# A change to a kernel

A Trainium2 kernel in raw Bass. Each change is traced through the code before it is run; then its result is given, and at the end why.

## The inputs

The reference program's inputs, by name, type and shape:

~~~text
x: float32 [50000, 128]
src: int32 [25000]
dst: int32 [25000]
L0_gnn_W1: float32 [128, 256]
L0_gnn_b1: float32 [256]
L0_gnn_W2: float32 [256, 128]
L0_gnn_b2: float32 [128]
L1_gnn_W_msg: float32 [128, 128]
L1_gnn_b_msg: float32 [128]
L1_gnn_W_att: float32 [256, 1]
L1_gnn_b_att: float32 [1]
L1_gnn_W_ih: float32 [384, 128]
L1_gnn_b_ih: float32 [384]
L1_gnn_W_hh: float32 [384, 128]
L1_gnn_b_hh: float32 [384]
L1_gnn_gamma: float32 [128]
L1_gnn_beta: float32 [128]
~~~

## The kernel

This version passes the check below. Parts that the changes do not touch are left out, as marked.

~~~python
from contextlib import ExitStack
import concourse.bass as bass
import numpy as np
from concourse import mybir
N = 50000
E = 25000
D = 128
P = 128
J = 4
GN = J * P
NG = -(-N // GN)
NP = NG * GN
NT = NG * J
TAIL = N - (NG - 1) * GN
U = 4
KEPT = 58
FREE = NG - KEPT
FIRST_COLS = 7 * J
PAIRS = 5
STEPPED = 2
OH_SLOTS = 2
ET = -(-E // P)
BATCHES = ET // (2 * PAIRS)
REST = ET // 2 - BATCHES * PAIRS
EP = ET * P
EL = EP + P
DM = D + 2
FAST_COLS = ((0, 128), (128, 192), (320, 192))
W = len(FAST_COLS)
WT = W * NG
WIDE = 2 * P
BACK = max(at % P for at, n in FAST_COLS)
LATE = NG - 4
GATES_OF_SLOT = [len(range(first, LATE + 2, 4)) for first in (4, 2)]
GATES = sum(GATES_OF_SLOT)
OWN_ROWS = NG - 2
AD_CHUNKS = [min(P, NT - at) for at in range(0, NT, P)]
NOWHERE = 1000.0
PAD_DST = 65535
SKIP = 1 << 20
SURE = 1e30
LN_EPS = 1e-5
BN_EPS = 1e-5
ALU = mybir.AluOpType
ACT = mybir.ActivationFunctionType
AX_X = mybir.AxisListType.X
# ... lines 47 to 51 left out
    def __init__(self, cols, wide, spans, parts, landings):
        self.cols = cols
        self.wide, self.spans, self.parts = wide, spans, parts
        self.landings = landings
    def gathered(self, n, g):
        per_group = 16 * self.landings
        return g.dma(4, self.landings) + per_group * n * groups_of_slot(g.slot(4), 4)
def tiles_of(at, n):
    return range(at // P, -(-(at + n) // P))
SLOW = Mode([(P * j, P) for j in range(J)], P, [(0, P)] * J, [[(j, 0)] for j in range(J)], 1)
FAST = Mode(FAST_COLS, WIDE, [(at - P * tiles_of(at, n)[0], P * len(tiles_of(at, n))) for at, n in FAST_COLS],
            [[(w, P * (j - tiles_of(at, n)[0])) for w, (at, n) in enumerate(FAST_COLS) if j in tiles_of(at, n)] for j in range(J)], W)
class Group:
    def __init__(self, i, c, kept=None, unroll=U):
        self.i, self.c, self.unroll = i, c, unroll
        self.index = i * unroll + c
        self.fixed = isinstance(i, int)
        self.kept = self.index >= FREE if self.fixed else kept
    def slot(self, k):
        return self.c % k
    def done(self):
        return self.i * self.unroll + (self.c + 1)
    def freed(self, k):
        return self.i * self.unroll + (self.c + 1 - k)
    def gate_early(self):
        return self.c % 2 == 0 and not (self.fixed and not 2 <= self.index < LATE + 2)
    def gate(self):
        return self.i * (self.unroll // 2) + self.c // 2
    def gate_slot(self):
        return self.c // 2 % 2
    def gate_dma(self):
        return 16 * (self.i * (self.unroll // 4) + (self.c // 2 - 1) // 2 + 1)
    def gate_dma_freed(self):
        return 16 * (self.i * (self.unroll // 4) + (self.c // 2 - 1) // 2)
    def pairs(self):
        return self.i * (self.unroll // 2) + (self.c + 1) // 2
    def dma(self, k, n=1):
        return self.i * (16 * n * (self.unroll // k)) + 16 * n * (self.c // k + 1)
    def dma_freed(self, k, n=1):
        return self.i * (16 * n * (self.unroll // k)) + 16 * n * (self.c // k)
class Turn(Group):
    def __init__(self, i, c):
        super().__init__(i, c, unroll=8)
        self.turn = self.index
        self.kept = self.turn >= 2 * FREE or c % 2 == 1 if self.fixed else c % 2 == 1
        if self.fixed and self.turn >= 2 * FREE:
            self.index = self.turn
        else:
            self.index = i * 4 + c // 2 + (FREE if self.kept else 0)
    def fetched(self):
        return Group(self.i, self.c // 2, unroll=4)
def groups_of_slot(u, k):
    return len(range(u, NG, k))
def wait_all_dmas(eng, slots, n=1, groups=NG):
    for u, sem in enumerate(slots):
        eng.wait_ge(sem, 16 * n * len(range(u, groups, len(slots))))
def wait(eng, sem, value):
    if isinstance(value, int) and value <= 0:
        return
    eng.wait_ge(sem, value)
def in_register(eng, value):
    return value if isinstance(value, int) else eng.to_reg(value)
def run_pass(eng, step, lag, kept_only=False, unroll=U):
    def at(i, u, kept=None):
        def group_of(stage_lag):
            g = Group(i, u - stage_lag, kept, unroll)
            return None if g.fixed and not (FREE if kept_only else 0) <= g.index < NG else g
        return group_of
    first, border, last = -(-(lag + unroll) // unroll), FREE // unroll, NG // unroll
    if not kept_only:
        for t in range(first * unroll):
            step(at(t // unroll, t % unroll))
        with eng.Fori(first, border) as i:
            for u in range(unroll):
                step(at(i, u, False))
# ... lines 127 to 131 left out
    for t in range(last * unroll, NG + lag):
        step(at(t // unroll, t % unroll))
def run_turns(eng, step, lag):
    def at(i, u):
        def turn_of(stage_lag):
            t = Turn(i, u - stage_lag) if not isinstance(i, int) else Turn(*divmod(i * 8 + u - stage_lag, 8))
            return None if t.fixed and not 0 <= t.turn < NG else t
        return turn_of
    first, last = -(-(lag + 8) // 8), 2 * FREE // 8
    for t in range(first * 8):
        step(at(t // 8, t % 8))
    with eng.Fori(first, last) as i:
        for u in range(8):
            step(at(i, u))
    for t in range(last * 8, NG + lag):
        step(at(t // 8, t % 8))
def build_gnn(nc, x, xT, src, dst, w1, b1, w2, b2, wmsg, bmsg, watt, batt, wih, bih, whh, bhh, gamma, beta, out):
    ctx = ExitStack()
    with ctx:
        def sb(name, shape, dt=F32):
            return ctx.enter_context(nc.sbuf_tensor(name, shape, dt))
        def sem(name):
            return ctx.enter_context(nc.semaphore(name))
        def sems(name, k):
            return [sem(f"{name}{u}") for u in range(k)]
        XP = nc.dram_tensor("XP", [NG, P, J * D], F32).ap()
        G2 = nc.dram_tensor("G2", [NG, P, J * D], F32).ap()
        MT = nc.dram_tensor("MT", [NG, P, J * DM], F32).ap()
        SUM = nc.dram_tensor("SUM", [NG, P, J * D], F32).ap()
        SUMM = nc.dram_tensor("SUMM", [NG, P, J * DM], F32).ap()
        OWN = nc.dram_tensor("OWN", [NG, P, J * D], F32).ap()
        YT = nc.dram_tensor("YT", [NG, P, GN], F32).ap()
        HT = nc.dram_tensor("HT", [FREE, P, GN], F32).ap()
        HN = nc.dram_tensor("HN", [FREE, P, GN], F32).ap()
        HR = nc.dram_tensor("HR", [NG, P, GN], F32).ap()
        AD = nc.dram_tensor("AD", [NG, J, P], F32).ap()
        DQ = nc.dram_tensor("DQ", [NG, J, P], F32).ap()
# ... lines 169 to 175 left out
        def group_of_table(table, g):
            return table[bass.ds(g.index, 1)].rearrange("a p n -> (a p) n")
        def row_of_group(table, g):
            return table[bass.ds(g.index, 1)].rearrange("a j p -> a (j p)").to_broadcast([P, GN])
        bank = [ctx.enter_context(nc.psum_tensor(f"bank{b}", [P, 512], F32)) for b in range(8)]
# ... lines 181 to 183 left out
        after = sb("after", [P, P])
# ... lines 185 to 200 left out
        ROWI = sb("ROWI", [P, WT], I32)
        LOC = sb("LOC", [P, J * NG])
        WD = sb("WD", [P, J * NG])
        DINV = sb("DINV", [P, NT])
        DSQ = sb("DSQ", [P, NT])
        slow_i = sb("slow_i", [P, 1], I32)
        def several(name, n, shape, dt=F32):
            return [sb(f"{name}{u}", shape, dt) for u in range(n)]
        e_src = sb("e_src", [P, ET], I32)
# ... lines 210 to 216 left out
        def two(name, shape, dt=F32):
            return [sb(f"{name}{u}", shape, dt) for u in range(2)]
        st6 = several("st6", 4, [P, J, 6])
        st_s = several("st_s", 4, [P, J])
        st_d = several("st_d", 4, [P, J])
        st_v = several("st_v", 4, [P, J])
        st_q = several("st_q", 4, [P, J])
        st_r = several("st_r", 4, [P, J])
        st_m = several("st_m", 4, [P, J])
        p_s = several("p_s", 4, [P, 2 * J])
        p_d = several("p_d", 4, [P, 2 * J])
        p_v = several("p_v", 4, [P, 2 * J])
        p_q = several("p_q", 4, [P, 2 * J])
        p_r = several("p_r", 4, [P, 2 * J])
        p_m = several("p_m", 4, [P, 2 * J])
        hsum = sb("hsum", [P, NG])
        hsq = sb("hsq", [P, NG])
        bn = sb("bn", [P, 8])
        gath = several("gath", 4, [P, J, DM])
        pst6 = [tile[:].rearrange("p j d -> p (j d)")[:, 0:2 * J * 6].rearrange("p (j s) -> p j s", s=6) for tile in gath]
        onehot = several("onehot", 2, [P, W * WIDE])
        zeros = gath[0][:].rearrange("p j d -> p (j d)")
        e_col, e_same, e_junk = (onehot[0][:, at * P:(at + 1) * P] for at in range(3))
        e_msg, e_tgt = (onehot[0][:, 3 * P + at * DM:3 * P + (at + 1) * DM] for at in range(2))
        e_sum, e_new = (onehot[1][:, at * DM:(at + 1) * DM] for at in range(2))
        keep = sb("keep", [P, KEPT * GN])
        def kept(g, at=0, n=GN):
            return keep[:, bass.ds((g.index - FREE) * GN + at, n)]
        spare = [tile[:].rearrange("p j d -> p (j d)") for tile in gath]
        spare_i = [rows.bitcast(I32) for rows in spare]
        dst_e, src_e = spare_i[0][:, 0:ET], spare_i[0][:, ET:2 * ET]
        hi_i, lo_i = spare_i[1][:, 0:ET], spare_i[1][:, ET:2 * ET]
        hi_f, lo_f = (rows.bitcast(F16)[:, 0:ET].rearrange("p (n b) -> p n b", b=2) for rows in (spare[2], spare[2][:, ET:]))
        deg = spare[3][:, 0:NT]
        win_one, win_q, win_run, win_deg = (tile[:, at:at + W * P].rearrange("p (w e) -> p w e", w=W)
                                            for tile in onehot for at in (0, W * P))
        first_steps = ExitStack()
        def early(name, shape, dt=F32):
            return first_steps.enter_context(nc.sbuf_tensor(name, shape, dt))
# ... lines 256 to 294 left out
        def names(*counts):
            left = iter(pages)
            return [[next(left)[:, 0:GN] for _ in range(n)] for n in counts]
# ... lines 298 to 303 left out
        AD_ALL = DSQ
# ... lines 305 to 307 left out
        o_t, y_late, o_h, y_soon, o_o = names(4, 4, 4, 4, 8)
# ... lines 309 to 334 left out
        a_st = sems("a_st", 4)
        a_oh, a_agg, a_xbs, a_own, a_trc, a_hid, a_relu, a_out, a_gs, a_rs = (
            sem("a_" + k) for k in "oh agg xb own trc hid relu out g r".split())
        a_xin, dq_st = sems("a_xin", 2), sem("dq_st")
        own_st = sems("own_st_in", 4)
        n_in, n_yst, n_mst = own_st, sems("n_yst", 4), sems("mst_ost", 8)
        n_oh, n_agg, n_zz, n_s6, n_sd, n_dq, n_var, n_root, n_rs, n_yy, n_tr, n_trc, n_mm, n_mc, n_adt, n_ad, n_hn, n_hk = (
            sem("n_" + k) for k in "oh agg zz s6 sd dq var root rs yy tr trc mm mc adt ad hn hk".split())
        h_st, ad_st = sems("h_st", 4), sem("ad_st")
        c_iny, c_ina, h_in = sems("c_iny", 4), sems("c_ina", 4), sems("h_in", 4)
        c_sgs, c_oh, c_agg, c_aT, c_pr, c_pz, c_pi, c_rs, c_zs, c_t1, c_t2, c_ns, c_ds, c_zd, c_hh, c_sqs = (
            sem("c_" + k) for k in "sg oh agg aT pr pz pi rs zs t1 t2 ns d zd hh sqs".split())
        n_gp, gr_copied, gr_moved = a_agg, a_gs, a_st[0:2]
        bn_v, bn_r, bn_ok = sem("bn_v"), sem("bn_r"), sem("bn_ok")
        o_iny, o_st = sems("o_iny", 4) + s_st[4:], n_mst
        o_q, o_tr, o_s6, o_sd, o_dq, o_var, o_root, o_rs, o_oo = (sem("o_" + k) for k in "q tr s6 sd dq var root rs oo".split())
        def rows_stored(k):
            return 16 * groups_of_slot(k, 4)
        W_LOADS = 15
        CONSTS = 15
        ROUND = 16 * FREE // 4
        def scaled_in(g):
            return s_all[g.slot(8) if g.kept else g.slot(4)]
        def scaled_st(g):
            return s_st[g.slot(8) if g.kept else g.slot(4)]
        def scaled_freed(g):
            first = FREE + (g.slot(8) - FREE) % 8
            return g.i * 16 - 16 * (first // 8) + (ROUND if g.slot(8) < 4 else 0) if g.kept else g.dma_freed(4)
        def scaled_stored(k):
            return 16 * len(range(FREE + (k - FREE) % 8, NG, 8))
        def wait_scaled_stored(eng):
            for k in range(8):
                eng.wait_ge(s_st[k], (ROUND if k < 4 else 0) + scaled_stored(k))
        def messages_stored(k):
            return 16 * len(range(k, NG, 8))
        def general_clear(sp, n, table, width, stored):
            flag = sp.value_load(slow_i[0:1, 0:1], min_val=0, max_val=1)
            with sp.If(flag > 0):
                stored()
                sp.wait_ge(gen["tables"], 2 + 4 * (n + 1))
                with sp.Fori(0, NG) as g:
                    sp.dma_start(table[bass.ds(g, 1)].rearrange("a p n -> (a p) n"), zeros[:, 0:J * width])\
                      .then_inc(gen["clear"], 16)
            stored()
# ... lines 379 to 400 left out
        def general_act(act, n):
            flag = act.value_load(slow_i[0:1, 0:1], min_val=0, max_val=1)
            with act.If(flag > 0):
                q = gen
                with act.Fori(0, ET) as t:
                    act.wait_ge(q["msg"], t + 1)
                    nc.scalar.activation(e_att[:, 1:2], e_att[:, 0:1], ACT.Sigmoid).then_inc(q["att"], 1)
        def general_tensor(pe, n, width, free=lambda: None):
            flag = pe.value_load(slow_i[0:1, 0:1], min_val=0, max_val=1)
            q = gen
            with pe.If(flag > 0):
                free()
                with pe.Fori(0, ET) as t:
                    pe.wait_ge(q["idx"], t + (n * ET + 1))
                    nc.tensor.transpose(bank[5][:, 0:P], e_col[:], ident[:]).then_inc(q["colT"], 1)
                    pe.wait_ge(q["same"], t + (n * ET + 1))
                    nc.tensor.matmul(bank[6][:, 0:width], e_same[:], e_msg[:, 0:width], start=True, stop=True).then_inc(q["prod"], 1)
# ... lines 418 to 459 left out
        def _(sp):
# ... lines 461 to 475 left out
            with sp.Fori(0, KEPT // 2) as i:
                for u in range(2):
                    sp.dma_start(keep[:, bass.ds(i * (2 * GN) + u * GN, GN)],
                                 x[bass.ds(i * 2 + (FREE + u), 1)].rearrange("a p n -> (a p) n")).then_inc(kept_in, 16)
            def scale(group_of):
                if (g := group_of(0)) and not g.kept:
                    k = g.slot(4)
                    if not (g.fixed and g.index < 4):
                        wait(sp, s_done, g.freed(4))
                        sp.dma_start(s_x[k], group_of_table(x, g)).then_inc(x_in[k], 16)
                if g := group_of(3):
                    done, half = in_register(sp, g.done()), in_register(sp, g.done() - FREE)
                    wait(sp, s_done, done)
                    if g.kept:
                        wait(sp, s_half, half)
                    sp.dma_start(group_of_table(XP, g), scaled_in(g)).then_inc(scaled_st(g), 16)
            run_pass(sp, scale, 3, unroll=8)
# ... lines 493 to 511 left out
            def conv_stored():
                wait_all_dmas(sp, a_st)
                wait_all_dmas(sp, own_st)
# ... lines 515 to 536 left out
            def gate_store(g):
                wait(sp, gr_copied, NG + g.gate())
                sp.dma_start(group_of_table(HR, g), n_gr[g.gate_slot()]).then_inc(gr_moved[g.gate_slot()], 16)
# ... lines 540 to 549 left out
            def stored():
                for k in range(2):
                    sp.wait_ge(gr_moved[k], rows_stored(k) + 16 * GATES_OF_SLOT[k])
                wait_all_dmas(sp, n_yst)
                wait_all_dmas(sp, n_mst)
                sp.wait_ge(ad_st, 32)
                wait_all_dmas(sp, h_st, 1, FREE)
# ... lines 557 to 562 left out
            def gru(group_of):
# ... lines 564 to 571 left out
                if g := group_of(2):
                    k = g.slot(4)
                    wait(sp, c_ds, g.freed(4))
                    wait(sp, c_pz, g.freed(4))
                    if not (g.fixed and g.index < 2):
                        sp.dma_start(c_y[k], group_of_table(YT, g)).then_inc(c_iny[k], 16)
                    if not g.kept:
                        wait(sp, c_t1, g.freed(4))
                        sp.dma_start(c_hn[k], group_of_table(HN, g)).then_inc(h_in[k], 16)
                if (g := group_of(7)) and not g.kept:
                    k = g.slot(4)
                    wait(sp, c_hh, g.done())
# ... lines 584 to 587 left out
            def final(turn_of):
                if g := turn_of(0):
                    k = g.slot(8)
                    if g.fixed and g.turn == 4:
                        sp.wait_ge(c_sgs, NG)
                    wait(sp, o_tr, g.freed(8))
                    if not g.kept:
                        sp.dma_start(o_h[k // 2], group_of_table(HT, g)).then_inc(h_in[k // 2], 16)
                    sp.dma_start(o_y[k], group_of_table(YT, g)).then_inc(o_iny[k], 16)
                if g := turn_of(14):
                    k = g.slot(8)
                    wait(sp, o_oo, g.done())
                    sp.dma_start(group_of_table(out, g), o_o[k]).then_inc(o_st[k], 16)
            run_turns(sp, final, 14)
            for k in range(8):
                sp.wait_ge(o_st[k], 2 * messages_stored(k))
        @block.gpsimd
        def _(pool):
            exact = dict(allow_small_or_imprecise_dtypes=True)
            nc.gpsimd.iota(col_h[:], [[1, NT], [0, 2]], base=0, channel_multiplier=0, **exact).then_inc(consts, 1)
            nc.gpsimd.iota(col_s[:], [[1, NT + 1]], base=-1, channel_multiplier=0, **exact).then_inc(consts, 1)
# ... lines 609 to 662 left out
            def scaled_rows_stored():
                wait_scaled_stored(pool)
            def conv_rows_stored():
                wait_all_dmas(pool, a_st)
                pool.wait_ge(a_agg, NG)
            def norm_rows_stored():
                wait_all_dmas(pool, n_yst)
                wait_all_dmas(pool, n_mst)
                pool.wait_ge(n_agg, NG)
# ... lines 672 to 689 left out
        def _(act):
# ... lines 691 to 703 left out
            act.wait_ge(dinv_ready, 1)
            def scale(group_of):
                if g := group_of(0):
                    if g.fixed and g.index == 1:
# ... lines 708 to 746 left out
            def norm(group_of):
# ... lines 748 to 750 left out
                if g := group_of(2):
                    k = g.slot(4)
                    wait(act, n_var, g.done())
                    nc.scalar.activation(st_q[k][:], st_v[k][:], ACT.Sqrt, bias=eps_sb[:, 0:1], scale=1.0 / D).then_inc(n_root, 1)
                if (g := group_of(3)) and not (g.fixed and g.index >= OWN_ROWS):
                    k = g.slot(4)
# ... lines 757 to 768 left out
            def hidden(g):
                k = g.slot(4)
                wait(act, n_hn, g.done())
                if not g.kept:
                    wait(act, h_st[k], g.dma_freed(4))
                nc.scalar.activation(kept(g) if g.kept else n_h[k], bank[6 + g.gate_slot()][:], ACT.Copy).then_inc(n_hk, 1)
                if g.gate_early() and not (g.fixed and g.index >= LATE):
                    reset_gate(g)
            def reset_gate(g):
                k = g.gate_slot()
                wait(act, n_gp, NG + g.gate())
                wait(act, gr_moved[k], rows_stored(k) + g.gate_dma_freed())
                nc.scalar.activation(n_gr[k], bank[7 - k][:], ACT.Copy).then_inc(gr_copied, 1)
# ... lines 782 to 797 left out
            def gru(group_of, mode):
                if g := group_of(4):
                    k = g.slot(2)
                    wait(act, c_pz, g.done())
                    wait(act, c_zd, g.freed(2))
                    nc.scalar.activation(c_z[k], bank_z[k][:], ACT.Sigmoid, bias=brz_sb[:, 1:2]).then_inc(c_zs, 1)
                if g := group_of(4):
                    k = g.slot(2)
                    wait(act, c_t2, g.done())
                    nc.scalar.activation(c_t[k], c_t[k], ACT.Tanh, bias=bih_sb[:, 2:3]).then_inc(c_ns, 1)
                if g := group_of(2):
                    k = g.slot(2)
# ... lines 810 to 812 left out
                if g := group_of(3):
                    k = g.slot(2)
                    wait(act, c_pr, g.done())
                    wait(act, c_hh, g.freed(2))
                    nc.scalar.activation(c_r[k], bank_r[k][:], ACT.Sigmoid, bias=brz_sb[:, 0:1]).then_inc(c_rs, 1)
                if g := group_of(0):
                    k = g.slot(4)
# ... lines 820 to 839 left out
            def batch_root():
                nc.scalar.activation(p_q[0][:, 0:1], eps_sb[:, 0:1], ACT.Sqrt)
                act.wait_ge(bn_v, 1)
                nc.scalar.activation(bn[:, 3:4], bn[:, 2:3], ACT.Sqrt, bias=eps_sb[:, 1:2]).then_inc(bn_r, 1)
            with act.If(flag < 1):
                run_pass(act, lambda group_of: gru(group_of, FAST), 5)
                batch_root()
            with act.If(flag > 0):
                run_pass(act, lambda group_of: gru(group_of, SLOW), 5)
                batch_root()
            act.wait_ge(c_hh, NG)
            wait_all_dmas(act, h_st, 2, FREE)
            def final(turn_of):
                if (g := turn_of(3)) and g.c % 2:
                    k = g.slot(8) // 2
                    wait(act, o_var, g.pairs())
                    nc.scalar.activation(p_q[k][:], p_v[k][:], ACT.Sqrt, bias=eps_sb[:, 0:1], scale=1.0 / D).then_inc(o_root, 1)
                if g := turn_of(6):
                    k = g.slot(8)
                    wait(act, o_rs, Group(g.i, g.c // 2 * 2 + 1, unroll=8).pairs())
                    wait(act, o_st[k], g.dma_freed(8) + messages_stored(k))
                    for j in range(J):
                        m = g.slot(2) * J + j
                        last = nc.scalar.activation(o_o[k][:, j * D:(j + 1) * D], bank[k][:, j * D:(j + 1) * D], ACT.Identity,
                                                    bias=p_m[k // 2][:, m:m + 1], scale=p_r[k // 2][:, m:m + 1])
                    last.then_inc(o_oo, 1)
            run_turns(act, final, 6)
        @block.vector
        def _(dve):
            count = [0]
            def link(ins):
                count[0] += 1
                ins.then_inc(dchain, 1)
                dve.wait_ge(dchain, count[0])
            nc.vector.memset(batt_sb[:, 1:2], 0.0)
            nc.vector.memset(eps_sb[:, 0:1], LN_EPS)
# ... lines 876 to 883 left out
            def one_hots(n):
                slot, at = n % OH_SLOTS, n * PAIRS
                pairs, tested = (PAIRS, PAIRS - STEPPED) if n < BATCHES else (REST, REST)
                wait(dve, oh_used, n + 1 - OH_SLOTS)
                def one_hot_pairs(made, parts, width, pairs):
                    return nc.vector.tensor_tensor(made[:, slot, 0:pairs], col_h[:, 0:width, :].unsqueeze(1).to_broadcast([P, pairs, width, 2]),
                                                   parts[:, at:at + pairs, :].unsqueeze(2).to_broadcast([P, pairs, width, 2]), ALU.is_equal)
                one_hot_pairs(oh_lo, lo_f, P, pairs)
                one_hot_pairs(oh_hi, hi_f, NT, tested).then_inc(oh_ready, 1)
# ... lines 893 to 912 left out
            def degrees(at, end):
                link(nc.vector.tensor_copy(t_b[:, at:end], bank[2][:, at:end]))
                link(nc.vector.scalar_tensor_tensor(t_a[:, at:end], bank[2][:, at + 1:end + 1], 2.0, t_b[:, at:end], ALU.add, ALU.subtract))
                nc.vector.scalar_tensor_tensor(deg[:, at:end], t_a[:, at:end], 0.5, bank[0][:, at:end], ALU.mult, ALU.add).then_inc(deg_plus, 1)
            def inverse_roots(n, at, end):
                dve.wait_ge(deg_plus, n)
                dve.wait_ge(rooted, n)
                link(nc.vector.reciprocal(DINV[:, at:end], root[:, at:end]))
                link(nc.vector.tensor_tensor(t_a[:, at:end], DINV[:, at:end], DINV[:, at:end], ALU.mult))
                link(nc.vector.tensor_tensor(t_b[:, at:end], t_a[:, at:end], deg[:, at:end], ALU.mult))
                link(nc.vector.tensor_scalar(t_a[:, at:end], t_b[:, at:end], -0.5, 1.5, ALU.mult, ALU.add))
                nc.vector.tensor_tensor(DINV[:, at:end], DINV[:, at:end], t_a[:, at:end], ALU.mult).then_inc(dinv_ready, 1)
# ... lines 925 to 931 left out
            def table_row(to, of, tmp):
                link(nc.vector.tensor_scalar(to, of, P - 1, 2, ALU.bitwise_and, ALU.logical_shift_left))
                link(nc.vector.tensor_scalar(tmp, of, 7, J - 1, ALU.logical_shift_right, ALU.bitwise_and))
                link(nc.vector.tensor_tensor(to, to, tmp, ALU.bitwise_or))
                link(nc.vector.tensor_scalar(tmp, of, 9, 9, ALU.logical_shift_right, ALU.logical_shift_left))
                link(nc.vector.tensor_tensor(to, to, tmp, ALU.bitwise_or))
            def per_window(col):
                return col[q].unsqueeze(2).to_broadcast([NG, W, P])
            def in_one_row(t, first, last):
                return t[q].rearrange("p w e -> p (w e)")[:, first:last]
# ... lines 942 to 981 left out
            nc.vector.memset(e_att[:], 0.0).then_inc(ready, 1)
            def scale(group_of):
                if g := group_of(0):
                    if g.fixed and g.index == FREE:
                        wait(dve, s_done, FREE)
                    wait(dve, scaled_st(g), scaled_freed(g))
                    for j in range(3):
                        last = nc.vector.tensor_scalar(scaled_in(g)[:, j * D:(j + 1) * D], kept(g, j * D, D),
                                                       DINV[:, bass.ds(g.index * J + j, 1)], None, ALU.mult)
                    last.then_inc(s_half, 1)
# ... lines 992 to 1014 left out
            def by_tile(rows):
                return rows.rearrange("p (j d) -> p j d", j=J)
            def both_ways(step, lag, unroll=U):
                flag = dve.value_load(slow_i[0:1, 0:1], min_val=0, max_val=1)
                with dve.If(flag < 1):
                    run_pass(dve, lambda group_of: step(group_of, FAST), lag, unroll=unroll)
                with dve.If(flag > 0):
                    run_pass(dve, lambda group_of: step(group_of, SLOW), lag, unroll=unroll)
            def column(table, g, w):
                return table[:, bass.ds(g.index + w * NG, 1)]
            def conv(group_of, mode):
                if g := group_of(2):
# ... lines 1027 to 1029 left out
                    wait(dve, a_hid, g.freed(2))
                    nc.vector.tensor_tensor(a_T[k], bank[k][:], a_t[k], ALU.add).then_inc(a_trc, 1)
                if g := group_of(0):
                    wait(dve, a_agg, g.freed(2))
# ... lines 1034 to 1037 left out
                if g := group_of(1):
                    k = g.slot(2)
                    wait(dve, a_xin[k], g.dma(2, 2))
                    wait(dve, a_trc, g.freed(2))
                    nc.vector.tensor_tensor(a_t[k], a_xt[k], a_dq[k], ALU.mult).then_inc(a_own, 1)
                if g := group_of(5):
# ... lines 1044 to 1101 left out
            def row_stats(g, rows_of, s6, used):
                k = g.slot(4)
                wait(dve, used, g.freed(4))
                for j in range(J):
                    last = nc.vector.bn_stats(st6[k][:, j, :], rows_of(j))
                last.then_inc(s6, 1)
# ... lines 1108 to 1172 left out
            def batch_map():
# ... lines 1174 to 1181 left out
                dve.wait_ge(bn_r, 1)
                link(nc.vector.reciprocal(bn[:, 4:5], bn[:, 3:4]))
                link(nc.vector.tensor_tensor(bn[:, 5:6], gb_sb[:, 0:1], bn[:, 4:5], ALU.mult))
                link(nc.vector.tensor_tensor(bn[:, 7:8], bn[:, 5:6], bn[:, 0:1], ALU.mult))
# ... lines 1186 to 1189 left out
                run_pass(dve, lambda group_of: gru(group_of, FAST), 4)
                batch_map()
            count[0] = chained
            with dve.If(flag > 0):
                run_pass(dve, lambda group_of: gru(group_of, SLOW), 4)
                batch_map()
            wait_all_dmas(dve, h_st, 2, FREE)
            def final(turn_of):
                if g := turn_of(2):
                    k = g.slot(4)
                    wait(dve, o_tr, g.done())
                    wait(dve, o_var, Group(g.i, g.c // 2 * 2 - 7, unroll=8).pairs())
                    for j in range(J):
                        last = nc.vector.bn_stats(pst6[g.slot(8) // 2][:, g.slot(2) * J + j, :], bank[g.slot(8)][:, j * D:(j + 1) * D])
                    last.then_inc(o_s6, 1)
                e = turn_of(5)
                if e and e.c % 2 == 0:
                    e = None
                if (g := turn_of(2)) and g.c % 2 == 0:
                    g = None
                if e:
                    k = e.slot(8) // 2
                    wait(dve, o_root, e.pairs())
                    nc.vector.reciprocal(p_r[k][:], p_q[k][:]).then_inc(o_dq, 1)
                if g:
                    k = g.slot(8) // 2
                    wait(dve, o_s6, g.done())
                    wait(dve, o_oo, g.freed(8))
                    part = [pst6[k][:, :, n:n + 1].rearrange("p j a -> p (j a)") for n in range(6)]
                    nc.vector.tensor_tensor(p_d[k][:], part[1], part[4], ALU.subtract).then_inc(o_sd, 1)
                    nc.vector.tensor_tensor(p_s[k][:], part[1], part[4], ALU.add)
                    nc.vector.tensor_tensor(p_v[k][:], part[2], part[5], ALU.add)
                    wait(dve, o_sd, g.i * 8 + (g.c // 2 * 2 + 1))
                    nc.vector.tensor_tensor(p_d[k][:], p_d[k][:], p_d[k][:], ALU.mult).then_inc(o_sd, 1)
                if e:
                    k = e.slot(8) // 2
                    wait(dve, o_dq, e.pairs())
                    nc.vector.scalar_tensor_tensor(p_m[k][:], p_s[k][:], -0.5, p_r[k][:], ALU.mult, ALU.mult).then_inc(o_rs, 1)
                if g:
                    k = g.slot(8) // 2
                    wait(dve, o_sd, g.i * 8 + (g.c // 2 * 2 + 2))
                    nc.vector.scalar_tensor_tensor(p_v[k][:], p_d[k][:], D / 4.0, p_v[k][:], ALU.mult, ALU.add).then_inc(o_var, 1)
            run_turns(dve, final, 5)
        @block.tensor
        def _(pe):
            pe.wait_ge(coarse, 1)
            pe.wait_ge(consts, CONSTS)
            for w in range(W):
                last = nc.tensor.matmul(bank[1][0:NG, w:w + 1], ended[:, w, :], ones[:, 0:1], start=True, stop=True)
            last.then_inc(coarse, 1)
            for n in range(BATCHES + 1):
                slot = n % OH_SLOTS
                pairs, tested = (PAIRS, PAIRS - STEPPED) if n < BATCHES else (REST, REST)
                pe.wait_ge(oh_ready, n + 2)
                for b in range(tested):
                    for c in range(2):
                        last = nc.tensor.matmul(bank[0][:, 0:NT], oh_lo[:, slot, b, :, c], oh_hi[:, slot, b, :, c],
                                                start=n == 0 and b + c == 0, stop=n == BATCHES and b == pairs - 1 and c == 1,
                                                skip_group_check=True)
                if tested < pairs:
                    pe.wait_ge(steps_ready, n + 1)
                for b in range(tested, pairs):
                    for c in range(2):
                        last = nc.tensor.matmul(bank[2][:, 0:NT + 1], oh_lo[:, slot, b, :, c], step_hi[:, slot, 2 * (b - tested) + c, 0:NT + 1],
                                                start=n == 0 and b == tested and c == 0, stop=n == BATCHES - 1 and b == pairs - 1 and c == 1,
                                                skip_group_check=True)
                last.then_inc(oh_used, 1)
# ... lines 1257 to 1282 left out
            def busy(n, b, width):
                for _ in range(n):
                    nc.tensor.matmul(bank[b][:, 0:width], ident[:], whh_sb[:, 0:width], start=True, stop=True)
            def both_ways(step, lag, unroll=U, begin=lambda: None, end=lambda: None):
                flag = pe.value_load(slow_i[0:1, 0:1], min_val=0, max_val=1)
                with pe.If(flag < 1):
                    begin()
                    run_pass(pe, lambda group_of: step(group_of, FAST), lag, unroll=unroll)
                    end()
                with pe.If(flag > 0):
                    run_pass(pe, lambda group_of: step(group_of, SLOW), lag, unroll=unroll)
                    end()
            def conv(group_of, mode):
                if g := group_of(1):
                    k = g.slot(2)
                    wait(pe, a_trc, g.freed(2))
                    wait(pe, a_oh, g.done())
                    wait(pe, landed[g.slot(4)], mode.gathered(0, g))
# ... lines 1301 to 1306 left out
                if g := group_of(2):
                    k = g.slot(2)
                    wait(pe, a_trc, g.done())
                    wait(pe, a_relu, g.freed(2))
                    for h in range(2):
# ... lines 1312 to 1322 left out
            def conv_begin():
                pe.wait_ge(s_half, KEPT)
                wait_scaled_stored(pe)
                busy(8, 7, 3 * D)
# ... lines 1327 to 1329 left out
            def recurrent(g):
                if g.c % 2:
                    wait(pe, n_hk, g.freed(1))
                else:
                    wait(pe, gr_copied, NG + min(g.gate() - 1, GATES) if g.fixed else NG + g.gate() - 1)
                nc.tensor.matmul(bank[6 + g.gate_slot()][:], whh_sb[:, 2 * D:3 * D], n_T[g.slot(4)], start=True, stop=True).then_inc(n_hn, 1)
                if g.gate_early() and not (g.fixed and g.index >= LATE):
                    reset_gate(g)
            def reset_gate(g):
                wait(pe, n_hk, g.freed(1))
                nc.tensor.matmul(bank[7 - g.gate_slot()][:], whh_sb[:, 0:D], n_T[g.slot(4)], start=True, stop=True).then_inc(n_gp, 1)
# ... lines 1341 to 1361 left out
            def transposes(g):
                k = g.slot(2)
                wait(pe, n_yy, g.done())
                wait(pe, n_trc, g.freed(2))
                for j in range(J):
                    last = nc.tensor.transpose(bank[2 + k][:, j * P:(j + 1) * P], n_m[g.slot(8)][:, j * DM:j * DM + D], ident[:])
                last.then_inc(n_tr, 1)
            def products(g):
                y = n_T[g.slot(4)]
                wait(pe, n_trc, g.done())
                if not (g.fixed and g.index >= LATE):
                    recurrent(g)
                wait(pe, n_mc, g.freed(2))
                for j in range(J):
                    last = nc.tensor.matmul(bank[4 + g.slot(2)][:, 2 * j:2 * j + 2], y[:, j * P:(j + 1) * P], watt_sb[:], start=True, stop=True)
                last.then_inc(n_mm, 1)
            def norm_end():
                late = [Group(index // 8, index % 8, unroll=8) for index in range(LATE, NG)]
                pe.wait_ge(n_trc, NG)
                recurrent(late[0])
                pe.wait_ge(n_mc, NG)
                for q, rows in enumerate(AD_CHUNKS):
                    last = nc.tensor.transpose(bank[3][0:rows, q * P:(q + 1) * P], AD_ALL[:, q * P:q * P + rows], ident[:])
                last.then_inc(n_adt, 1)
                reset_gate(late[0])
                for g in late[1:]:
                    recurrent(g)
            both_ways(norm, 6, unroll=8, end=norm_end)
            general_tensor(pe, 2, DM, lambda: pe.wait_ge(n_hk, NG))
            def gru(group_of, mode):
# ... lines 1392 to 1400 left out
                if g := group_of(3):
# ... lines 1402 to 1415 left out
                    wait(pe, c_zs, g.freed(2))
                    if not early_part:
                        nc.tensor.matmul(bank_z[k][:], whh_sb[:, D:2 * D], y, start=True, stop=False)
                    nc.tensor.matmul(bank_z[k][:], wc_sb[:, D:2 * D], a, start=False, stop=True).then_inc(c_pz, 1)
                if g := group_of(1):
# ... lines 1421 to 1424 left out
                    for w, (at, n) in enumerate(mode.cols):
                        last = nc.tensor.matmul(bank[k][:, at:at + n], gath[g.slot(4)][:, w, 0:D], onehot[k][:, at:at + n],
                                                start=True, stop=True)
                    last.then_inc(c_agg, 1)
                    if g.fixed and g.index == 0:
                        busy(4, 7, 3 * D)
            both_ways(gru, 3)
            for gates in (c_aT, c_rs, c_t1, c_t2, c_zs):
                pe.wait_ge(gates, NG)
            busy(4, 7, 3 * D)
            def final(turn_of):
                if g := turn_of(1):
                    k = g.slot(8)
                    out_bank = bank[k]
                    wait(pe, o_iny[k], g.dma(8) + (scaled_stored(k) if k >= 4 else 0))
                    wait(pe, o_oo, g.freed(8))
                    for part in (o_y[k], o_t[g.slot(4)]):
                        if part is o_t[g.slot(4)]:
                            wait(pe, o_q, g.done())
                        for j in range(J):
                            tile = slice(j * P, (j + 1) * P)
                            last = nc.tensor.matmul(out_bank[:, tile], part[:, tile], ident[:], is_transpose=True,
                                                    start=part is o_y[k] and j == 0, stop=part is o_t[g.slot(4)] and j == J - 1,
                                                    skip_group_check=True)
                    last.then_inc(o_tr, 1)
            run_turns(pe, final, 1)
_INS = ["x", "xT", "src", "dst", "W1", "b1", "W2", "b2", "W_msg", "b_msg", "W_att", "b_att", "W_ih", "b_ih", "W_hh", "b_hh", "gamma", "beta"]
def kernel(**inputs):
# ... lines 1453 to 1461 left out
    def columns(v):
        return np.ascontiguousarray(v.reshape(-1, P).T)
# ... lines 1464 to 1471 left out
    args = [nc.dram_tensor(f"in_{k}", arrays[k].shape, mybir.dt.from_np(arrays[k].dtype), kind="ExternalInput").ap() for k in _INS]
    result = nc.dram_tensor("out_y", [NG, P, J * D], F32, kind="ExternalOutput").ap()
# ... lines 1474 to 1478 left out
~~~

## The check

Each version is built for the chip and then run in the instruction-level simulator with its race detector on. The run must end, and the outputs must be finite and agree with the reference within bounds. A version can fail by a data race, a semaphore race, a deadlock, NaN or inf, wrong values, a read of memory that it has not written, or a refusal by the build. The simulator fills memory that was never written with NaN and refuses most reads of bytes that still belong to an earlier tile. The race detector takes semaphore waits and drains, with what follows from them, as order. Queue order serves between TensorE's matmuls and transposes, except in the row-tile case below; on another engine it does not order a compute instruction's write after an earlier compute instruction's read, whatever the distance. It also counts as data races, when nothing orders them, two engines on one PSUM bank and 32-partition quadrant, reads included; two matmuls from different row tiles of one tiling mode into one bank and quadrant; and two Pool instructions in which different Q7 cores both read or both write the same 16 partitions, the cores being counted from each operand's start partition. A wait on an engine's compute instruction covers its earlier compute instructions. Most reads of SBUF or PSUM bytes last written under another tensor's name are refused, padding included.

## Change 1, to the kernel above

~~~diff
--- before.py
+++ after.py
@@ -100,6 +100,18 @@
             self.index = i * 4 + c // 2 + (FREE if self.kept else 0)
     def fetched(self):
         return Group(self.i, self.c // 2, unroll=4)
+    def quads(self):
+        return self.i * 2 + (self.c // 4 + 1)
+    def quads_freed(self):
+        return self.i * 2 + (self.c // 4 - 1)
+    def closes(self):
+        return self.c % 4 == 3 or self.fixed and self.turn == NG - 1
+    def by_dve(self):
+        return self.c == 7
+    def written(self):
+        return self.i * 7 + (self.c + 1)
+    def written_before(self):
+        return (self.i - 1) * 7 + (self.c + 1)
 def groups_of_slot(u, k):
     return len(range(u, NG, k))
 def wait_all_dmas(eng, slots, n=1, groups=NG):
@@ -223,17 +235,17 @@
         st_q = several("st_q", 4, [P, J])
         st_r = several("st_r", 4, [P, J])
         st_m = several("st_m", 4, [P, J])
-        p_s = several("p_s", 4, [P, 2 * J])
-        p_d = several("p_d", 4, [P, 2 * J])
-        p_v = several("p_v", 4, [P, 2 * J])
-        p_q = several("p_q", 4, [P, 2 * J])
-        p_r = several("p_r", 4, [P, 2 * J])
-        p_m = several("p_m", 4, [P, 2 * J])
+        p_s = several("p_s", 2, [P, 4 * J])
+        p_d = several("p_d", 2, [P, 4 * J])
+        p_v = several("p_v", 2, [P, 4 * J])
+        p_q = several("p_q", 2, [P, 4 * J])
+        p_r = several("p_r", 2, [P, 4 * J])
+        p_m = several("p_m", 2, [P, 4 * J])
         hsum = sb("hsum", [P, NG])
         hsq = sb("hsq", [P, NG])
         bn = sb("bn", [P, 8])
         gath = several("gath", 4, [P, J, DM])
-        pst6 = [tile[:].rearrange("p j d -> p (j d)")[:, 0:2 * J * 6].rearrange("p (j s) -> p j s", s=6) for tile in gath]
+        pst6 = [tile[:].rearrange("p j d -> p (j d)")[:, 0:4 * J * 6].rearrange("p (j s) -> p j s", s=6) for tile in gath[0:2]]
         onehot = several("onehot", 2, [P, W * WIDE])
         zeros = gath[0][:].rearrange("p j d -> p (j d)")
         e_col, e_same, e_junk = (onehot[0][:, at * P:(at + 1) * P] for at in range(3))
@@ -346,6 +358,7 @@
             sem("c_" + k) for k in "sg oh agg aT pr pz pi rs zs t1 t2 ns d zd hh sqs".split())
         n_gp, gr_copied, gr_moved = a_agg, a_gs, a_st[0:2]
         bn_v, bn_r, bn_ok = sem("bn_v"), sem("bn_r"), sem("bn_ok")
+        o_dve = a_trc
         o_iny, o_st = sems("o_iny", 4) + s_st[4:], n_mst
         o_q, o_tr, o_s6, o_sd, o_dq, o_var, o_root, o_rs, o_oo = (sem("o_" + k) for k in "q tr s6 sd dq var root rs oo".split())
         def rows_stored(k):
@@ -365,6 +378,18 @@
         def wait_scaled_stored(eng):
             for k in range(8):
                 eng.wait_ge(s_st[k], (ROUND if k < 4 else 0) + scaled_stored(k))
+        def wait_written(eng, g):
+            if g.by_dve():
+                wait(eng, o_dve, g.i + (NG + 1))
+            else:
+                wait(eng, o_oo, g.written())
+        def wait_bank_written(eng, g):
+            if g.fixed and g.i == 0:
+                return
+            if g.by_dve():
+                wait(eng, o_dve, g.i + NG)
+            else:
+                wait(eng, o_oo, g.written_before())
         def messages_stored(k):
             return 16 * len(range(k, NG, 8))
         def general_clear(sp, n, table, width, stored):
@@ -596,7 +621,7 @@
                     sp.dma_start(o_y[k], group_of_table(YT, g)).then_inc(o_iny[k], 16)
                 if g := turn_of(14):
                     k = g.slot(8)
-                    wait(sp, o_oo, g.done())
+                    wait_written(sp, g)
                     sp.dma_start(group_of_table(out, g), o_o[k]).then_inc(o_st[k], 16)
             run_turns(sp, final, 14)
             for k in range(8):
@@ -850,20 +875,20 @@
             act.wait_ge(c_hh, NG)
             wait_all_dmas(act, h_st, 2, FREE)
             def final(turn_of):
-                if (g := turn_of(3)) and g.c % 2:
-                    k = g.slot(8) // 2
-                    wait(act, o_var, g.pairs())
+                if (g := turn_of(0)) and g.closes():
+                    k = g.c // 4
+                    wait(act, o_var, g.quads())
                     nc.scalar.activation(p_q[k][:], p_v[k][:], ACT.Sqrt, bias=eps_sb[:, 0:1], scale=1.0 / D).then_inc(o_root, 1)
-                if g := turn_of(6):
+                if (g := turn_of(4)) and not g.by_dve():
                     k = g.slot(8)
-                    wait(act, o_rs, Group(g.i, g.c // 2 * 2 + 1, unroll=8).pairs())
+                    wait(act, o_rs, g.quads())
                     wait(act, o_st[k], g.dma_freed(8) + messages_stored(k))
                     for j in range(J):
-                        m = g.slot(2) * J + j
+                        m = g.slot(4) * J + j
                         last = nc.scalar.activation(o_o[k][:, j * D:(j + 1) * D], bank[k][:, j * D:(j + 1) * D], ACT.Identity,
-                                                    bias=p_m[k // 2][:, m:m + 1], scale=p_r[k // 2][:, m:m + 1])
+                                                    bias=p_m[k // 4][:, m:m + 1], scale=p_r[k // 4][:, m:m + 1])
                     last.then_inc(o_oo, 1)
-            run_turns(act, final, 6)
+            run_turns(act, final, 4)
         @block.vector
         def _(dve):
             count = [0]
@@ -1196,40 +1221,38 @@
             wait_all_dmas(dve, h_st, 2, FREE)
             def final(turn_of):
                 if g := turn_of(2):
-                    k = g.slot(4)
                     wait(dve, o_tr, g.done())
-                    wait(dve, o_var, Group(g.i, g.c // 2 * 2 - 7, unroll=8).pairs())
+                    wait(dve, o_var, g.quads_freed())
                     for j in range(J):
-                        last = nc.vector.bn_stats(pst6[g.slot(8) // 2][:, g.slot(2) * J + j, :], bank[g.slot(8)][:, j * D:(j + 1) * D])
+                        last = nc.vector.bn_stats(pst6[g.c // 4][:, g.slot(4) * J + j, :], bank[g.slot(8)][:, j * D:(j + 1) * D])
                     last.then_inc(o_s6, 1)
-                e = turn_of(5)
-                if e and e.c % 2 == 0:
-                    e = None
-                if (g := turn_of(2)) and g.c % 2 == 0:
-                    g = None
-                if e:
-                    k = e.slot(8) // 2
-                    wait(dve, o_root, e.pairs())
-                    nc.vector.reciprocal(p_r[k][:], p_q[k][:]).then_inc(o_dq, 1)
-                if g:
-                    k = g.slot(8) // 2
-                    wait(dve, o_s6, g.done())
-                    wait(dve, o_oo, g.freed(8))
+                if (m := turn_of(3)) and m.closes():
+                    k = m.c // 4
+                    wait(dve, o_s6, m.done())
+                    wait_bank_written(dve, Turn(m.i, 4 * k + 3 - k))
                     part = [pst6[k][:, :, n:n + 1].rearrange("p j a -> p (j a)") for n in range(6)]
                     nc.vector.tensor_tensor(p_d[k][:], part[1], part[4], ALU.subtract).then_inc(o_sd, 1)
                     nc.vector.tensor_tensor(p_s[k][:], part[1], part[4], ALU.add)
                     nc.vector.tensor_tensor(p_v[k][:], part[2], part[5], ALU.add)
-                    wait(dve, o_sd, g.i * 8 + (g.c // 2 * 2 + 1))
+                    wait(dve, o_sd, m.i * 4 + (2 * k + 1))
                     nc.vector.tensor_tensor(p_d[k][:], p_d[k][:], p_d[k][:], ALU.mult).then_inc(o_sd, 1)
-                if e:
-                    k = e.slot(8) // 2
-                    wait(dve, o_dq, e.pairs())
+                    wait(dve, o_sd, m.i * 4 + (2 * k + 2))
+                    nc.vector.scalar_tensor_tensor(p_v[k][:], p_d[k][:], D / 4.0, p_v[k][:], ALU.mult, ALU.add).then_inc(o_var, 1)
+                if (e := turn_of(4)) and e.closes():
+                    k = e.c // 4
+                    wait(dve, o_root, e.quads())
+                    nc.vector.reciprocal(p_r[k][:], p_q[k][:]).then_inc(o_dq, 1)
+                    wait(dve, o_dq, e.quads())
                     nc.vector.scalar_tensor_tensor(p_m[k][:], p_s[k][:], -0.5, p_r[k][:], ALU.mult, ALU.mult).then_inc(o_rs, 1)
-                if g:
-                    k = g.slot(8) // 2
-                    wait(dve, o_sd, g.i * 8 + (g.c // 2 * 2 + 2))
-                    nc.vector.scalar_tensor_tensor(p_v[k][:], p_d[k][:], D / 4.0, p_v[k][:], ALU.mult, ALU.add).then_inc(o_var, 1)
-            run_turns(dve, final, 5)
+                    if e.by_dve():
+                        wait(dve, o_rs, e.quads())
+                        wait(dve, o_st[7], e.dma_freed(8) + messages_stored(7))
+                        for j in range(J):
+                            n = e.slot(4) * J + j
+                            last = nc.vector.tensor_scalar(o_o[7][:, j * D:(j + 1) * D], bank[7][:, j * D:(j + 1) * D],
+                                                           p_r[k][:, n:n + 1], p_m[k][:, n:n + 1], ALU.mult, ALU.add)
+                        last.then_inc(o_dve, 1)
+            run_turns(dve, final, 4)
         @block.tensor
         def _(pe):
             pe.wait_ge(coarse, 1)
@@ -1437,7 +1460,7 @@
                     k = g.slot(8)
                     out_bank = bank[k]
                     wait(pe, o_iny[k], g.dma(8) + (scaled_stored(k) if k >= 4 else 0))
-                    wait(pe, o_oo, g.freed(8))
+                    wait_bank_written(pe, g)
                     for part in (o_y[k], o_t[g.slot(4)]):
                         if part is o_t[g.slot(4)]:
                             wait(pe, o_q, g.done())
~~~

### Trace

1. The diff in its order.
   - `Turn` gains `quads`, `quads_freed`, `closes`, `by_dve`, `written` and `written_before`.
   - `p_s` to `p_m` go from four tiles of 8 columns to two of 16. `pst6` becomes two views of 96 floats on `gath[0:2]`.
   - `o_dve = a_trc` reuses a semaphore. `wait_written` and `wait_bank_written` choose between `o_dve` and `o_oo`.
   - SP's final store waits through `wait_written`.
   - ACT takes the root at lag 0 and the output at lag 4, skipping `by_dve()` turns.
   - DVE takes statistics at lag 2, the merge at lag 3 and the reciprocal and shift at lag 4. It also writes `o_o[7]` from `bank[7]` for `by_dve()` turns.
   - PE's bank wait becomes `wait_bank_written`.

2. Sizes. The six `p_` families keep 4*8 = 2*16 = 32 columns each. `pst6` uses 96 of the 520 floats in a `gath` tile. N = 50000 gives NG = 98, with FREE = 40. Indices `g.slot(4) * J + j` stay in 0..15. No space concern arises.

3. Last, partial quad. Turn 97 has i = 12, c = 1, and `closes()` is true through `self.turn == NG - 1`. The merge reads all 16 column groups. Columns for absent turns 98 and 99 hold the statistics of turns 90 and 91, written and finite. `quads()` gives 25, matching quads 0 to 24. The results for the absent turns are never used.

4. Operand legality. The DVE output is `tensor_scalar` with one PSUM input, two SBUF [P,1] fp32 pointer scalars and an SBUF destination. The two scalars share a dtype, as the Trainium skill's page on DVE scalar operands requires. `x * p_r + p_m` is the same map that ACT applies with scale and bias.

5. How turns are numbered in the loop. `run_turns` has `Turn(i, u - stage_lag) if not isinstance(i, int) else Turn(*divmod(...))`. Only the unrolled head and tail normalise c to 0..7. In the `Fori`, c is u minus the lag: -4..3 at lag 4, -1..6 at lag 1, -14..-7 at lag 14. `last` is 10. `first` is 2 for lags 1 and 4, and 3 for lag 14.

6. Do the new methods accept negative c? `quads()` at c = -1 is 2i + (-1) + 1 = 2i, correct for turn 8i-1. `closes()` uses `c % 4 == 3`, true at -1. Index k = -1 selects the second of two tiles, which is the right one. These close arithmetically.

7. `by_dve()` is `self.c == 7`. At lag 4 in the loop the turn that should match has c = -1, so the test is false on both engines. ACT's `not g.by_dve()` admits it and DVE's branch is absent. ACT therefore writes turns 15, 23, ..., 71, and DVE writes turn 7 in the head and, from the tail, 79, 87 and 95. No output is skipped, but the counters change: ACT posts eight `o_oo` increments per trip, not seven.

8. Count of `o_oo`. Turns 0..6 bring it to 7, turn 7 adds none, turn 8 brings it to 8. From there through turn 78 the completion of turn T leaves `o_oo` = T. `written()` and `written_before()` count seven per eight turns, and also treat c as lying in 0..7.

9. PE's first loop trip, i = 2, u = 0, lag 1: c = -1, turn 15, bank 7. `by_dve()` is false, so PE executes `wait(eng, o_oo, g.written_before())` with (2-1)*7 + 0 = 7. That is satisfied by ACT's turn 6. The last reader of bank 7 is DVE's `tensor_scalar` for turn 7, whose increment is on `o_dve` (98 to 99). Is that increment otherwise awaited?
   - `o_iny[7]` comes from SP's load of turn 15 after `wait(sp, o_tr, g.freed(8))`, which is 8. That covers PE's transposes of turn 7 only.
   - PE's previous turns wait on `o_oo` of at most 7.
   - `o_q` is not awaited for turn 15 until the second part, after the first four transposes have begun.
   - The instructions incrementing `o_q` are in lines left out. An indirect edge through an earlier `o_q` value cannot be excluded from print.

   On the printed lines, PE's write to bank 7 is unordered with DVE's read. The PSUM page says that sharing one bank and quadrant between engines at once is a collision.

10. SP's first loop trip gives a printed-line check. At i = 3, u = 0, c = -14, the turn is 10 and `o_o[2]` is stored. `written()` is 3*7 - 13 = 8. ACT's turn 10 completes only at `o_oo` = 10. The preceding fixed store, turn 9, waited for 7 + 2 = 9. In the same step SP's load of turn 24 waits `o_tr` >= 17. This covers PE's turn 16, whose own bank wait was 7 + 1 = 8. Nothing printed reaches ACT's turn 10. The DMA may read `o_o[2]` while ACT writes it: a data race on SBUF.

11. A middle trip widens the gap. At i = 6, c = -14, the store of turn 34 waits for 29 while 34 is needed. PE at i = 3, c = 0 (turn 24, bank 0) waits for 15, while ACT's turn 16 read ends at 16. The merge at c = -1 has k = -1 and forms `Turn(m.i, 0)`. At i = 4 this waits for 22 although ACT's turn 23 reads the quad being replaced.

12. Does a hang come before these? Early loop thresholds lie below attainable counts. DVE's merge of turn 15 waits for `o_oo` >= 8, ACT's turn 8, which precedes ACT's root for turn 15. The tail does hang: PE's turn 79 is fixed with i = 9, c = 7 and waits `o_dve` >= 107. Only turn 7 has added to 98, leaving 99. DVE's next increment, for turn 79, needs that very transpose. This stop is certain once reached, but lies some sixty turns after the races.

13. Weighing. The negative c breaks `by_dve()` and both count formulas. The unordered bank access at turn 15 and the unordered store of turn 10 are met first, in the first loop trips. The tail deadlock would follow if the run got that far. The forecast is a data race reported by the detector, with the hang as the second possibility.

Verdict before the run: it fails with a data race (chance of passing: 2 in 100).

### Result

The version failed with a data race.

~~~text
PsumBankConflict: PSUM bank conflict (core 0): PE WRITE(bank7) and the earlier DVE READ(bank7) both use PSUM bank 7, partitions 0-31, and nothing orders them: the earlier instruction is DVE instruction #3907 and engine PE is only synchronized with DVE instructions through #3903.
Prior Instruction I-20032 : DVE TensorScalarPtr out=[dt.float32@page4_set+384:[[520, 128], [1, 128]]] in=[dt.float32@bank7_set+384:[[512, 128], [1, 128]], dt.float32@p_r1_set+15:[[16, 128], [1, 1]], dt.float32@p_m1_set+15:[[16, 128], [1, 1]]] op0=AluOpType.mult reverse0=False op1=AluOpType.add reverse1=False apply_transpose=False is_tensor_scalar_addr=False is_scalar_tensor_tensor=False is_tensor_tensor_scan=False negate_second_output=False  update:S[a_trc]++1
Current Instruction I-25639 :  PE Matmult wait:S[o_oo]>=R[PE_tmp_25636] out=[dt.float32@bank7_set:[[512, 128], [1, 128]]] in=[dt.float32@ident_set:[[128, 128], [1, 128]], dt.float32@page20_set:[[512, 128], [1, 128]]] start_tensor_calc=True stop_tensor_calc=False is_transpose=True tile_size=(128, 128) tile_position=(0, 0) 
~~~

## Trying a fix

Steps 7 and 9 found it: the `a_trc` update (`o_dve`) belongs to DVE #3907 reading `bank7`; PE's first transpose waits `o_oo` and knows DVE only through #3903. Ownership, both counts and `wait_bank_written(dve, Turn(m.i, 4 * k + 3 - k))` must accept negative `c`; mending the methods corrects every caller.

~~~diff
--- before.py
+++ after.py
@@ -108,9 +108,9 @@
         return self.c % 4 == 3 or self.fixed and self.turn == NG - 1
     def by_dve(self):
-        return self.c == 7
+        return self.c % 8 == 7
     def written(self):
-        return self.i * 7 + (self.c + 1)
+        return self.i * 7 + (self.c // 8 * 7 + self.c % 8 + 1)
     def written_before(self):
-        return (self.i - 1) * 7 + (self.c + 1)
+        return self.i * 7 + ((self.c // 8 - 1) * 7 + self.c % 8 + 1)
 def groups_of_slot(u, k):
     return len(range(u, NG, k))
@@ -381,5 +381,5 @@
         def wait_written(eng, g):
             if g.by_dve():
-                wait(eng, o_dve, g.i + (NG + 1))
+                wait(eng, o_dve, g.i + (NG + 1 + g.c // 8))
             else:
                 wait(eng, o_oo, g.written())
@@ -388,5 +388,5 @@
                 return
             if g.by_dve():
-                wait(eng, o_dve, g.i + NG)
+                wait(eng, o_dve, g.i + (NG + g.c // 8))
             else:
                 wait(eng, o_oo, g.written_before())
@@ -1230,5 +1230,5 @@
                     k = m.c // 4
                     wait(dve, o_s6, m.done())
-                    wait_bank_written(dve, Turn(m.i, 4 * k + 3 - k))
+                    wait_bank_written(dve, Turn(m.i, 4 * k + 3 - k % 2))
                     part = [pst6[k][:, :, n:n + 1].rearrange("p j a -> p (j a)") for n in range(6)]
                     nc.vector.tensor_tensor(p_d[k][:], part[1], part[4], ALU.subtract).then_inc(o_sd, 1)
~~~

Turn 15 now waits for `o_dve` 99, the store of turn 10 for `o_oo` 10, and the merge at c = -1 uses c = -2. DVE takes turn 15 and every eighth after it, so turn 79 can reach its count of 107. The new risks are DVE's branch inside the loop, never executed before, and left-out Pool lines around `o_q`. The printed lag chain shows no cycle, so passing is likely. Chance of passing: 85 in 100.

The patched version passed the check.

The pass confirms that the patched version as a whole orders the work; no hunk was tested alone, and the patched version was not run on a chip. It cures the fault and keeps DVE's share in the loop. "mending the methods corrects every caller" is too wide: both `o_dve` thresholds needed edits of their own. The try also asks too much in saying that the merge's `wait_bank_written` must accept negative `c`. With the mended counts the old argument would make the merge of turn 31 wait for `o_oo` 22, ACT's turn 24, which is already ahead of the root that this merge feeds. That wait is one output later than the quad needs, but by the printed lines it neither races nor hangs; the new argument names the right turn. "Pool lines around `o_q`" guesses at left-out lines. The printed lines show no other place to mend.

## Why change 1 failed

The chip rule comes from the Trainium skill's PSUM page: TensorE writing and VectorE reading one bank and quadrant at the same time collide. The order rule is the check's: semaphore waits and drains, with what follows from them. Before the change, `wait(pe, o_oo, g.freed(8))` depended on `i * 8 + c` alone and used one counter for all outputs, so a negative `c` did no harm.

A chip is exposed too: overlap gives `PSUM_COLLISION` and wrong reads. By the printed counts it would also hang at turn 79 (not run).

The trace in hindsight. The forecast was right. Steps 5, 7 and 9 decided it, and they hold.

Step 9 left open an edge through the unprinted `o_q` lines. The message settles it: nothing orders the pair.

Step 11 goes wrong on the merge. The merge of turn 31 writes `p_d`, `p_s` and `p_v`, while ACT's turn 23 reads `p_r` and `p_m`. Those two are rewritten only after `wait(dve, o_root, e.quads())`, which waits for ACT's root of turn 31. ACT issues that root after its output of turn 23, and a wait on an engine's compute instruction covers its earlier compute instructions. The count of 22 is too low for turn 23, but it opens no race there.

The second faults (the early store, the stop at turn 79) were not seen in a run. The patched version has neither, and its merge count is right too: turn 10 waits for 21 - 14 + 3 = 10, the merge of turn 31 waits for 28 - 7 = 21, which is ACT's turn 22, the last ACT reader of that quad, and turn 79 waits for 107, which DVE's nine outputs through turn 71 supply.

To carry over. When work on a software-pipelined loop is split between engines by `c`, evaluate every predicate and count at the negative `c` that the lag produces inside the loop. In a loop of eight turns a trip, equality tests of `c` itself, and counts that step by other than eight for each `i` but by one for each `c`, need `c % 8` and `c // 8` or an equivalent carry into `i`. Formulas that depend on `i * 8 + c` alone survive without them.
